# Whole first version of a pre-LN two-block GNN in raw Bass: edge-list setup, gather and one-hot segment sums, node updates, LayerNorms and row movement through DRAM

A Trainium2 kernel in raw Bass, reviewed for correctness before it was run.

## The reference

~~~python
import numpy as np
import jax
import jax.numpy as jnp
def _softmax(x, axis=-1):
    return jax.nn.softmax(x, axis=axis)
def _gelu(x):
    return jax.nn.gelu(x, approximate=True)
def _silu(x):
    return jax.nn.silu(x)
def _sigmoid(x):
    return jax.nn.sigmoid(x)
def _layernorm(x, axis=-1, eps=1e-05):
    m = jnp.mean(x, axis=axis, keepdims=True)
    v = jnp.var(x, axis=axis, keepdims=True)
    return (x - m) / jnp.sqrt(v + eps)
def _scatter_add(tgt, idx, src, axis=0):
    return tgt.at[idx].add(src)
def _segment_sum(src, seg, n):
    return jax.ops.segment_sum(src, seg, n)
kernel_name = 'mk_gnn_preln_d2_gnn_r8_708ed3'
def setup_inputs(seed: int=0):
    np.random.seed(seed)
    _w = jnp.asarray
    def _rec_inputs():
        import jax
        import jax.numpy as jnp
        _gk = jax.random.key(seed)
        x = -0.000202 + 1 * jax.random.normal(jax.random.fold_in(_gk, 1), (12500, 64), jnp.float32)
        src = jax.random.randint(jax.random.fold_in(_gk, 2), (200000,), 0, 12500, jnp.int32)
        dst = jax.random.randint(jax.random.fold_in(_gk, 3), (200000,), 0, 12500, jnp.int32)
        _o = jnp.argsort(dst, stable=True)
        src = src[_o]
        dst = dst[_o]
        edge_attr_64 = -8.16379e-05 + 0.999858 * jax.random.normal(jax.random.fold_in(_gk, 11), (200000, 64), jnp.float32)
        return (x, src, dst, edge_attr_64)
    x, src, dst, edge_attr_64 = _rec_inputs()
    def _L0_gnn_setup():
        import jax, jax.numpy as jnp
        import numpy as np
        N_NODES = 12500
        def sage_conv(x, src, dst, w_self, w_nei, b):
            agg = jax.ops.segment_sum(x[src], dst, num_segments=N_NODES)
            deg = jax.ops.segment_sum(jnp.ones((src.shape[0], 1), x.dtype), dst, num_segments=N_NODES)
            mean = agg / jnp.maximum(deg, 1.0)
            return x @ w_self + mean @ w_nei + b
        key = jax.random.key(seed)
        ks = jax.random.split(key, 12)
        d_in, d_hid, d_out = (64, 64, 64)
        E = 200000
        s = lambda d: 1.0 / np.sqrt(d)
        return {'x': jax.random.normal(ks[0], (N_NODES, d_in), jnp.float32), 'edge_index': jax.random.randint(ks[1], (2, E), 0, N_NODES, jnp.int64), 'w_self1': jax.random.normal(ks[2], (d_in, d_hid), jnp.float32) * s(d_in), 'w_nei1': jax.random.normal(ks[3], (d_in, d_hid), jnp.float32) * s(d_in), 'b1': jnp.zeros((d_hid,), jnp.float32), 'w_self2': jax.random.normal(ks[4], (d_hid, d_hid), jnp.float32) * s(d_hid), 'w_nei2': jax.random.normal(ks[5], (d_hid, d_hid), jnp.float32) * s(d_hid), 'b2': jnp.zeros((d_hid,), jnp.float32), 'w_self3': jax.random.normal(ks[6], (d_hid, d_out), jnp.float32) * s(d_hid), 'w_nei3': jax.random.normal(ks[7], (d_hid, d_out), jnp.float32) * s(d_hid), 'b3': jnp.zeros((d_out,), jnp.float32)}
    _L0_gnn_all = _L0_gnn_setup()
    _L0_gnn_in = {k: v for k, v in _L0_gnn_all.items() if k in ('w_self1', 'w_nei1', 'b1', 'w_self2', 'w_nei2', 'b2', 'w_self3', 'w_nei3', 'b3')}
    del _L0_gnn_all
    def _L1_gnn_setup():
        import jax, jax.numpy as jnp
        import numpy as np
        N = 12500
        E = 200000
        D = 64
        key = jax.random.key(seed)
        ks = jax.random.split(key, 6)
        scale = 1.0 / np.sqrt(3 * D)
        return {'h_e': jax.random.normal(ks[0], (N, D), dtype=jnp.float32), 'h_r': jax.random.normal(ks[1], (E, D), dtype=jnp.float32), 'W1': jax.random.normal(ks[2], (3 * D, D), dtype=jnp.float32) * scale, 'b1': jnp.zeros((D,), dtype=jnp.float32), 'W2': jax.random.normal(ks[3], (3 * D, D), dtype=jnp.float32) * scale, 'b2': jnp.zeros((D,), dtype=jnp.float32), 'edge_index': jax.random.randint(ks[4], (2, E), 0, N, dtype=jnp.int64)}
    _L1_gnn_all = _L1_gnn_setup()
    _L1_gnn_in = {k: v for k, v in _L1_gnn_all.items() if k in ('W1', 'b1', 'W2', 'b2')}
    del _L1_gnn_all
    return {'x': x, 'src': src, 'dst': dst, 'edge_attr_64': edge_attr_64, 'L0_gnn_w_self1': _L0_gnn_in['w_self1'], 'L0_gnn_w_nei1': _L0_gnn_in['w_nei1'], 'L0_gnn_b1': _L0_gnn_in['b1'], 'L0_gnn_w_self2': _L0_gnn_in['w_self2'], 'L0_gnn_w_nei2': _L0_gnn_in['w_nei2'], 'L0_gnn_b2': _L0_gnn_in['b2'], 'L0_gnn_w_self3': _L0_gnn_in['w_self3'], 'L0_gnn_w_nei3': _L0_gnn_in['w_nei3'], 'L0_gnn_b3': _L0_gnn_in['b3'], 'L1_gnn_W1': _L1_gnn_in['W1'], 'L1_gnn_b1': _L1_gnn_in['b1'], 'L1_gnn_W2': _L1_gnn_in['W2'], 'L1_gnn_b2': _L1_gnn_in['b2']}
def reference(x, src, dst, edge_attr_64, L0_gnn_w_self1, L0_gnn_w_nei1, L0_gnn_b1, L0_gnn_w_self2, L0_gnn_w_nei2, L0_gnn_b2, L0_gnn_w_self3, L0_gnn_w_nei3, L0_gnn_b3, L1_gnn_W1, L1_gnn_b1, L1_gnn_W2, L1_gnn_b2):
    import jax
    import jax.numpy as jnp
    def _L0_gnn_ref(x, edge_index, w_self1, w_nei1, b1, w_self2, w_nei2, b2, w_self3, w_nei3, b3):
        import jax, jax.numpy as jnp
        import numpy as np
        N_NODES = 12500
        def sage_conv(x, src, dst, w_self, w_nei, b):
            agg = jax.ops.segment_sum(x[src], dst, num_segments=N_NODES)
            deg = jax.ops.segment_sum(jnp.ones((src.shape[0], 1), x.dtype), dst, num_segments=N_NODES)
            mean = agg / jnp.maximum(deg, 1.0)
            return x @ w_self + mean @ w_nei + b
        src, dst = (edge_index[0], edge_index[1])
        h = jax.nn.relu(sage_conv(x, src, dst, w_self1, w_nei1, b1))
        h = jax.nn.relu(sage_conv(h, src, dst, w_self2, w_nei2, b2))
        h = sage_conv(h, src, dst, w_self3, w_nei3, b3)
        return h
    def _L1_gnn_ref(h_e, h_r, W1, b1, W2, b2, edge_index):
        import jax, jax.numpy as jnp
        import numpy as np
        N = 12500
        E = 200000
        D = 64
        src = edge_index[0]
        dst = edge_index[1]
        n = h_e.shape[0]
        deg = jax.ops.segment_sum(jnp.ones((src.shape[0],), h_e.dtype), dst, num_segments=n)
        inv_deg = (1.0 / jnp.maximum(deg, 1.0))[:, None]
        nbr_r = jax.ops.segment_sum(h_r, dst, num_segments=n) * inv_deg
        def layer(h, W, b):
            nbr_x = jax.ops.segment_sum(h[src], dst, num_segments=n) * inv_deg
            z = jnp.concatenate([h, nbr_x, nbr_r], axis=1)
            return jax.nn.relu(z @ W + b)
        h = layer(h_e, W1, b1)
        h = layer(h, W2, b2)
        return h
    edge_index = jnp.stack([src, dst])
    h = jnp.maximum(_layernorm(x, axis=-1), 0.0)
    x = x + _L0_gnn_ref(h, edge_index, L0_gnn_w_self1, L0_gnn_w_nei1, L0_gnn_b1, L0_gnn_w_self2, L0_gnn_w_nei2, L0_gnn_b2, L0_gnn_w_self3, L0_gnn_w_nei3, L0_gnn_b3)
    h = jnp.maximum(_layernorm(x, axis=-1), 0.0)
    x = x + _L1_gnn_ref(h, edge_attr_64, L1_gnn_W1, L1_gnn_b1, L1_gnn_W2, L1_gnn_b2, edge_index)
    return x
_drawn_inputs = setup_inputs
def setup_inputs(seed=0):
    import zlib
    import numpy as np
    out = dict(_drawn_inputs(seed))
    spreads = {'L0_gnn_b1': (0.0, 0.1),
     'L0_gnn_b2': (0.0, 0.1),
     'L0_gnn_b3': (0.0, 0.1),
     'L1_gnn_b1': (0.0, 0.32),
     'L1_gnn_b2': (0.0, 0.1)}
    factors = {}
    for name, (base, spread) in spreads.items():
        noise = np.random.default_rng([zlib.crc32(name.encode()), seed]).standard_normal(out[name].shape)
        drawn = base * np.exp(spread * noise) if base else spread * noise
        out[name] = jnp.asarray(drawn.astype(out[name].dtype))
    for name, factor in factors.items():
        out[name] = (out[name] * factor).astype(out[name].dtype)
    return out
~~~

## The kernel

A first version; none has passed the check yet.

The kernel runs three SAGE layers and two edge-conditioned layers, each block behind a LayerNorm with ReLU and a residual. Edges sorted by destination are cut into units of 512, and every unit sums into a 64-node window through one-hot matmuls fed by indirect gathers from a DRAM row table. Node features live transposed in two SBUF buffers that alternate between layers, while row-major copies go back to DRAM for the next gather. All five engines run their own loops, joined by counting semaphores with initial credits.

~~~python
from contextlib import ExitStack
import concourse.bass as bass
from concourse import mybir
F32 = mybir.dt.float32
I32 = mybir.dt.int32
U32 = mybir.dt.uint32
ALU = mybir.AluOpType
ACT = mybir.ActivationFunctionType
AX_X = mybir.AxisListType.X
P = 128
N = 12500
E = 200000
D = 64
EPS = 1e-05
NODES_PP = -(-N // P)
NPAD = P * NODES_PP
TILES = 4
UNIT = P * TILES
WIN = 64
UPG = 2
TPG = UPG * TILES
GROUPS = 196
UNITS = GROUPS * UPG
RING = 4
ITERS = GROUPS // RING
ZPIECE = -(-(N + WIN) // ITERS)
ZW = ITERS * ZPIECE
assert ZW >= NPAD and GROUPS % RING == 0 and UNITS * UNIT >= E
CH = 7
BODY = 2 * CH
BODIES = NODES_PP // BODY
CHUNKS = 2 * BODIES
TCOLS = CH * D
LAYERS = 5
FULL_BLOCKS = E // (P * UNIT)
TAIL_UNITS = UNITS - FULL_BLOCKS * P
TAIL_FULL = (E - FULL_BLOCKS * P * UNIT) // UNIT
TAIL_REST = E - (FULL_BLOCKS * P + TAIL_FULL) * UNIT
LAST_P = P - 1
LAST_NODES = N - LAST_P * NODES_PP
XSPLIT = 112
SUMS_CREDIT = 4
class Steps:
    def __init__(self, eng, sem):
        self.eng, self.sem, self.base, self.per, self.index, self.n = eng, sem, 0, 0, None, 0
    def enter(self, per, index):
        self.per, self.index, self.n = per, index, 0
    def leave(self, trips):
        self.base += self.per * trips
        self.per, self.index, self.n = 0, None, 0
    def done(self, ins):
        ins.then_inc(self.sem, 1)
        if self.index is None:
            self.base += 1
            self.eng.wait_ge(self.sem, self.base)
        else:
            self.n += 1
            self.eng.wait_ge(self.sem, self.base + self.per * self.index + self.n)
def program(nc, a, out):
    with ExitStack() as ctx:
        def sb(name, shape, dt=F32):
            return ctx.enter_context(nc.sbuf_tensor(name, shape, dt))
        def psum(name, shape):
            return ctx.enter_context(nc.psum_tensor(name, shape, F32))
        def sem(name):
            return ctx.enter_context(nc.semaphore(name))
        table = [nc.dram_tensor(f"table{i}", (NPAD, D), F32).ap() for i in range(2)]
        x1_dram = nc.dram_tensor("x1_rows", (NPAD, D), F32).ap()
        z = [sb(f"z{i}", [P, ZW]) for i in range(2)]
        rd = sb("rd", [P, ZW])
        src_t = sb("src_t", [P, UNITS * TILES])
        dst_t = sb("dst_t", [P, UNITS * TILES])
        msg = sb("msg", [P, RING, TPG, 2 * D])
        idx = sb("idx", [P, RING, TPG], U32)
        onehot = sb("onehot", [P, 2, TPG, WIN])
        xin = sb("xin", [P, BODY, D])
        cent = sb("cent", [P, BODY, D])
        vbuf = sb("vbuf", [P, BODY, D])
        hbuf = sb("hbuf", [P, 2, CH, D])
        mean = sb("mean", [P, BODY])
        var = sb("var", [P, BODY])
        std = sb("std", [P, BODY])
        eps = sb("eps", [P, 1])
        ident = sb("ident", [P, P])
        ones = sb("ones", [P, P])
        diag = sb("diag", [P, P])
        iota = sb("iota", [P, WIN])
        iota_r = sb("iota_r", [P, WIN])
        shift = sb("shift", [P, 1])
        zeros = sb("zeros", [P, ZPIECE])
        wcat = sb("wcat", [P, LAYERS, D])
        wr = sb("wr", [P, 2, D])
        bias_bc = sb("bias_bc", [P, LAYERS, D])
        bias_col = sb("bias_col", [D, LAYERS])
        dlow = sb("dlow", [P, 4])
        dhigh = sb("dhigh", [P, 4])
        dspan = sb("dspan", [P, 4])
        pspan = sb("pspan", [P, 1])
        span_i = sb("span_i", [1, 1], I32)
        base_f = sb("base_f", [1, UNITS])
        base_m = sb("base_m", [1, UNITS])
        base_i = sb("base_i", [1, UNITS], I32)
        RB = 4 * UNIT
        rows_i = [z[1][:, i * RB:(i + 1) * RB].bitcast(I32).rearrange("p (b e) -> p b e", b=4)
                  for i in range(2)]
        rows_f = [z[1][:, (2 + i) * RB:(3 + i) * RB].rearrange("p (b e) -> p b e", b=4) for i in range(2)]
        ps_sum = [psum(f"ps_sum{i}", [P, 2, UPG, WIN]) for i in range(2)]
        ps_node = [psum(f"ps_node{i}", [P, CH * D]) for i in range(2)]
        ps_hT = [psum(f"ps_hT{i}", [P, 512]) for i in range(2)]
        ps_tr = psum("ps_tr", [P, 1024])
        consts_loaded = sem("consts_loaded")
        rows_loaded = sem("rows_loaded")
        rows_padded = sem("rows_padded")
        pool_consts = sem("pool_consts")
        z_cleared = sem("z_cleared")
        rows_float = sem("rows_float")
        tr_ready = sem("tr_ready")
        tr_read = sem("tr_read")
        diag_ready = sem("diag_ready")
        rows_done = sem("rows_done")
        dve_steps = sem("dve_steps")
        round_steps = sem("round_steps")
        x_loaded = sem("x_loaded")
        x1_ready = sem("x1_ready")
        x1_stored = sem("x1_stored")
        centered = sem("centered")
        squared = sem("squared")
        var_ready = sem("var_ready")
        std_ready = sem("std_ready")
        normed = sem("normed")
        h_ready = sem("h_ready")
        hT_turned = sem("hT_turned")
        hT_placed = sem("hT_placed")
        stored = [sem(f"stored{i}") for i in range(2)]
        out_ready = sem("out_ready")
        out_stored = sem("out_stored")
        out_free = sem("out_free")
        idx_ready = sem("idx_ready")
        msg_ready = [sem(f"msg_ready{i}") for i in range(RING)]
        attr_ready = [sem(f"attr_ready{i}") for i in range(RING)]
        onehot_ready = sem("onehot_ready")
        summed = sem("summed")
        sums_added = sem("sums_added")
        base_ready = sem("base_ready")
        scaled = sem("scaled")
        node_ready = sem("node_ready")
        node_read = sem("node_read")
        hT_ready = sem("hT_ready")
        hT_read = sem("hT_read")
        r_scaled = sem("r_scaled")
        W_SAGE = [("L0_gnn_w_self1", "L0_gnn_w_nei1"), ("L0_gnn_w_self2", "L0_gnn_w_nei2"),
                  ("L0_gnn_w_self3", "L0_gnn_w_nei3")]
        W_EDGE = ["L1_gnn_W1", "L1_gnn_W2"]
        BIAS = ["L0_gnn_b1", "L0_gnn_b2", "L0_gnn_b3", "L1_gnn_b1", "L1_gnn_b2"]
        N_CONSTS = 2 * 3 + 2 * 2 + 2 * LAYERS
        N_ROWS = 6
        HT_STAGE = {0: 0, 1: 1, 3: 2}
        N_HT = 2 * CHUNKS
        LN_STAGE = {-1: 0, 2: 1}
        X_STAGE = {-1: 0, 2: 1, 4: 2}
        STORE_STAGE = {-1: 0, 0: 1, 1: 2, 2: 3, 3: 4}
        def rows_of(t):
            return t.rearrange("(p j) f -> p j f", j=NODES_PP)
        def by_node(buf, lo, hi, j):
            return buf[lo:hi, 0:NPAD].rearrange("k (p j) -> k p j", j=NODES_PP)[:, :, j]
        def by_places(buf, lo, hi, j, n):
            return buf[lo:hi, 0:NPAD].rearrange("k (p j) -> k p j", j=NODES_PP)[:, :, bass.ds(j, n)]
        def rounds_of(eng):
            eng.wait_ge(base_ready, 1)
            span = eng.value_load(span_i[0:1, 0:1], min_val=0, max_val=N)
            return eng.snap(span // WIN + 1, min_val=1, max_val=N // WIN + 1)
        block = ctx.enter_context(nc.Block())
        @block.sync
        def _(sp):
            for lst, name in ((0, "src"), (1, "dst")):
                full = FULL_BLOCKS * P * UNIT
                sp.dma_start(rows_i[lst][:, 0:FULL_BLOCKS, :],
                             a[name][0:full].rearrange("(b p e) -> p b e", p=P, e=UNIT)).then_inc(rows_loaded, 16)
            sp.wait_ge(rows_padded, 1)
            for lst, name in ((0, "src"), (1, "dst")):
                full = FULL_BLOCKS * P * UNIT
                rest = full + TAIL_FULL * UNIT
                sp.dma_start(rows_i[lst][0:TAIL_FULL, 3, :],
                             a[name][full:rest].rearrange("(p e) -> p e", e=UNIT)).then_inc(rows_loaded, 16)
                sp.dma_start(rows_i[lst][TAIL_FULL:TAIL_FULL + 1, 3, 0:TAIL_REST],
                             a[name][rest:E].rearrange("(p e) -> p e", p=1)).then_inc(rows_loaded, 16)
            def load_rows(layer):
                padded = layer == 4
                t = x1_dram if padded else a["x"]
                for k in range(BODIES):
                    body = X_STAGE[layer] * BODIES + k
                    if body > 0:
                        sp.wait_ge(centered if body <= 2 * BODIES else out_ready, body if body <= 2 * BODIES else 2 * (body - 2 * BODIES))
                    if layer == 2 and k > 0:
                        sp.wait_ge(x1_stored, 16 * k)
                    src = t[0:LAST_P * NODES_PP, :].rearrange("(p j) f -> p j f", j=NODES_PP)
                    js = slice(k * BODY, (k + 1) * BODY)
                    sp.dma_start(xin[0:XSPLIT, :, :], src[0:XSPLIT, js, :]).then_inc(x_loaded, 16)
                    sp.dma_start(xin[XSPLIT:LAST_P, :, :], src[XSPLIT:LAST_P, js, :]).then_inc(x_loaded, 16)
                    lo = LAST_P * NODES_PP + k * BODY
                    n = min(BODY, N - lo)
                    if n <= 0:
                        lo, n = 0, BODY
                    sp.dma_start(xin[LAST_P:P, 0:n, :], t[lo:lo + n, :].rearrange("(o j) f -> o j f", o=1)
                                 ).then_inc(x_loaded, 16)
                    if layer == 2:
                        sp.wait_ge(x1_ready, k + 1)
                        sp.dma_start(rows_of(x1_dram)[:, js, :], xin[:, :, :]).then_inc(x1_stored, 16)
                    if layer == 2 or layer == -1:
                        for b in range(2):
                            store_chunk(layer, k, b)
                    if layer == 4:
                        for b in range(2):
                            store_out(k, b)
            def store_chunk(layer, k, b):
                sp.wait_ge(h_ready, STORE_STAGE[layer] * CHUNKS + 2 * k + b + 1)
                sp.dma_start(rows_of(table[(layer + 1) % 2])[:, bass.ds(BODY * k + CH * b, CH), :],
                             hbuf[:, b, :, :]).then_inc(stored[b], 16)
            outs = [0]
            def store_out(k, b):
                q = 2 * k + b
                sp.wait_ge(out_ready, q + 1)
                dst = out[0:LAST_P * NODES_PP, :].rearrange("(p j) f -> p j f", j=NODES_PP)
                js = slice(q * CH, (q + 1) * CH)
                sp.dma_start(dst[0:XSPLIT, js, :], hbuf[0:XSPLIT, b, :, :]).then_inc(out_stored, 16)
                sp.dma_start(dst[XSPLIT:LAST_P, js, :], hbuf[XSPLIT:LAST_P, b, :, :]).then_inc(out_stored, 16)
                outs[0] += 32
                n = min(CH, LAST_NODES - q * CH)
                if n > 0:
                    lo = LAST_P * NODES_PP + q * CH
                    sp.dma_start(out[lo:lo + n, :].rearrange("(o j) f -> o j f", o=1),
                                 hbuf[LAST_P:P, b, 0:n, :]).then_inc(out_stored, 16)
                    outs[0] += 16
                sp.wait_ge(out_stored, outs[0])
                sp.sem_inc(out_free, 1)
            load_rows(-1)
            for n, (ws, wn) in enumerate(W_SAGE):
                sp.dma_start(wcat[0:D, n, :], a[ws]).then_inc(consts_loaded, 16)
                sp.dma_start(wcat[D:P, n, :], a[wn]).then_inc(consts_loaded, 16)
            for n, w in enumerate(W_EDGE):
                sp.dma_start(wcat[:, 3 + n, :], a[w][0:P, :]).then_inc(consts_loaded, 16)
                sp.dma_start(wr[0:D, n, :], a[w][P:P + D, :]).then_inc(consts_loaded, 16)
            for n, w in enumerate(BIAS):
                sp.dma_start(bias_bc[:, n, :], a[w].rearrange("(o f) -> o f", o=1).to_broadcast([P, D])
                             ).then_inc(consts_loaded, 16)
                sp.dma_start(bias_col[:, n:n + 1], a[w].rearrange("(f o) -> f o", o=1)
                             ).then_inc(consts_loaded, 16)
            rounds = rounds_of(sp)
            def attr_group(it, g, i):
                sp.wait_ge(summed, 4 * it + g + 1)
                static = isinstance(i, int)
                for_last = static and (RING * i + g) * UPG >= FULL_BLOCKS * P + TAIL_FULL
                e0 = (RING * i + g) * (UPG * UNIT)
                dst = msg[:, g, :, 0:D]
                if for_last:
                    sp.dma_start(dst[0:TAIL_REST // TILES, 0:TILES, :],
                                 a["edge_attr_64"][E - TAIL_REST:E, :].rearrange("(p j) f -> p j f", j=TILES)
                                 ).then_inc(attr_ready[g], 32)
                    return
                rows = a["edge_attr_64"][bass.ds(e0, UPG * UNIT), :]
                for u in range(UPG):
                    sp.dma_start(dst[:, u * TILES:(u + 1) * TILES, :],
                                 rows[u * UNIT:(u + 1) * UNIT, :].rearrange("(p j) f -> p j f", j=TILES)
                                 ).then_inc(attr_ready[g], 16)
            with sp.Fori(0, rounds) as r:
                with sp.Fori(0, ITERS - 1) as i:
                    for g in range(RING):
                        attr_group(r * ITERS + i, g, i)
                for g in range(RING):
                    attr_group(r * ITERS + (ITERS - 1), g, ITERS - 1)
            for layer in range(LAYERS):
                if layer in (2, 4):
                    load_rows(layer)
                else:
                    with sp.Fori(0, BODIES) as k:
                        for b in range(2):
                            store_chunk(layer, k, b)
            sp.wait_ge(x1_stored, 16 * BODIES)
            for b in range(2):
                sp.wait_ge(stored[b], 16 * BODIES * len(STORE_STAGE))
        @block.gpsimd
        def _(pool):
            pool.memset(ident[:], 0.0).then_inc(pool_consts, 1)
            pool.memset(ones[:], 1.0).then_inc(pool_consts, 1)
            pool.wait_ge(pool_consts, 2)
            pool.affine_select(out=ident[:], in_=ident[:], compare_op=ALU.not_equal, fill=1.0, base=0,
                               pattern=[[-1, P]], channel_multiplier=1).then_inc(pool_consts, 1)
            pool.iota(iota[:], [[1, WIN]], base=0, channel_multiplier=0,
                      allow_small_or_imprecise_dtypes=True).then_inc(pool_consts, 1)
            pool.memset(zeros[:], 0.0).then_inc(pool_consts, 1)
            pool.memset(eps[:], EPS).then_inc(pool_consts, 1)
            pool.wait_ge(pool_consts, 6)
            pool.memset(wr[D:P, :, :], 0.0).then_inc(pool_consts, 1)
            pool.wait_ge(pool_consts, 7)
            pool.memset(z[0][D:P, :], 0.0).then_inc(z_cleared, 1)
            pool.wait_ge(z_cleared, 1)
            pool.memset(rd[:], 0.0).then_inc(z_cleared, 1)
            pool.wait_ge(z_cleared, 2)
            pool.wait_ge(rows_done, 1)
            pool.memset(z[1][0:D, :], 0.0).then_inc(z_cleared, 1)
            pool.wait_ge(z_cleared, 3)
            rounds = rounds_of(pool)
            for layer in range(LAYERS):
                for b in range(2):
                    pool.wait_ge(stored[b], 16 * BODIES * (layer + 1))
                pool.nop(nofuse=True)
                with pool.Fori(0, rounds) as r:
                    with pool.Fori(0, ITERS) as i:
                        it = (rounds * layer + r) * ITERS + i
                        for g in range(RING):
                            pool.wait_ge(idx_ready, 4 * it + g + 1)
                            pool.nop(nofuse=True)
                            for t in range(TPG):
                                pool.indirect_dma_start(
                                    out=msg[:, g, t, D:2 * D], out_offset=None,
                                    in_=table[layer % 2][:, :],
                                    in_offset=bass.IndirectOffsetOnAxis(ap=idx[:, g, t:t + 1], axis=0),
                                ).then_inc(msg_ready[g], 16)
        @block.tensor
        def _(pe):
            pe.sem_inc(summed, RING)
            pe.wait_ge(pool_consts, 7)
            turned = 0
            for lst in range(2):
                for blk in range(4):
                    n = P if blk < FULL_BLOCKS else TAIL_UNITS
                    if turned == 0:
                        pe.wait_ge(rows_float, 1)
                    if turned == 4:
                        pe.wait_ge(rows_float, 2)
                    if turned >= 2:
                        pe.wait_ge(tr_read, turned - 1)
                    for j in range(TILES):
                        last = nc.tensor.transpose(
                            ps_hT[turned % 2][:, j * P:j * P + n],
                            rows_f[lst][0:n, blk, :].rearrange("s (p j) -> s p j", j=TILES)[:, :, j],
                            ident[0:n, 0:n])
                    last.then_inc(tr_ready, 1)
                    turned += 1
            for blk in range(4):
                n = P if blk < FULL_BLOCKS else TAIL_UNITS
                pe.wait_ge(diag_ready, blk + 1)
                nc.tensor.matmul(ps_tr[:, blk * P:blk * P + n], ones[0:n, :], diag[0:n, 0:n],
                                 start=True, stop=True).then_inc(tr_ready, 1)
            nc.tensor.transpose(ps_tr[0:1, 512:512 + P], pspan[:, 0:1], ident[:]).then_inc(tr_ready, 1)
            placed = [0]
            def turn_body(layer, k):
                for b in range(2):
                    q = LN_STAGE[layer] * CHUNKS + 2 * k + b
                    pe.wait_ge(h_ready, STORE_STAGE[layer] * CHUNKS + 2 * k + b + 1)
                    pe.wait_ge(hT_placed, q + 1)
                    pe.nop(nofuse=True)
                    for j in range(CH):
                        last = nc.tensor.transpose(ps_tr[0:D, j * P:(j + 1) * P], hbuf[:, b, j, :], ident[:])
                    last.then_inc(hT_turned, 1)
            pe.wait_ge(base_ready, 1)
            turn_body(-1, 0)
            with pe.Fori(1, BODIES) as k:
                turn_body(-1, k)
            rounds = rounds_of(pe)
            pe.wait_ge(consts_loaded, 16 * N_CONSTS)
            for layer in range(LAYERS):
                cur = layer % 2
                lo = 0 if layer == 0 else D
                with pe.Fori(0, rounds) as r:
                    with pe.Fori(0, ITERS) as i:
                        it = (rounds * layer + r) * ITERS + i
                        for g in range(RING):
                            n = 4 * it + g
                            ps = ps_sum[g % 2]
                            pe.wait_ge(onehot_ready, n + 1)
                            pe.wait_ge(sums_added, 2 * n + 2)
                            pe.wait_ge(msg_ready[g], 16 * TPG * (it + 1))
                            if layer == 0:
                                pe.wait_ge(attr_ready[g], 32 * (it + 1))
                            for u in range(UPG):
                                for j in range(TILES if layer == 0 else 0):
                                    nc.tensor.matmul(ps[:, 1, u, :], ones[:, :], onehot[:, g % 2, u * TILES + j, :],
                                                     start=j == 0, stop=j == TILES - 1)
                                for j in range(TILES):
                                    t = u * TILES + j
                                    if layer == 0:
                                        to, what = ps[:, 0, u, :], msg[:, g, t, :]
                                    else:
                                        to, what = ps[D:P, 0, u, :], msg[:, g, t, D:2 * D]
                                    last = nc.tensor.matmul(to, what, onehot[:, g % 2, t, :],
                                                            start=j == 0, stop=j == TILES - 1)
                            last.then_inc(summed, 1)
                if layer in (1, 2, 4):
                    pe.wait_ge(hT_read, 2 + N_HT * (HT_STAGE[layer - 1] + 1))
                else:
                    pe.wait_ge(hT_placed, 1 + CHUNKS * (LN_STAGE[-1 if layer == 0 else 2] + 1))
                for k in range(BODIES):
                    for b in range(2):
                        m = CHUNKS * layer + 2 * k + b
                        pe.wait_ge(scaled, m + 1)
                        pe.wait_ge(node_read, m + 1)
                        for j in range(CH):
                            o = ps_node[b][:, j * D:(j + 1) * D]
                            at = BODY * k + (CH * b + j)
                            last = nc.tensor.matmul(o, by_node(z[cur], 0, P, at), wcat[:, layer, :],
                                                    start=True, stop=layer < 3)
                            if layer >= 3:
                                last = nc.tensor.matmul(o, by_node(rd, 0, D, at), wr[0:D, layer - 3, :],
                                                        start=False, stop=True)
                        last.then_inc(node_ready, 1)
                    if layer == 2:
                        turn_body(layer, k)
                if layer in HT_STAGE:
                    with pe.Fori(0, N_HT // 2) as k:
                        for b in range(2):
                            m = N_HT * HT_STAGE[layer] + 2 * k + b
                            cols = bass.ds(2 * TCOLS * k + TCOLS * b, TCOLS)
                            pe.wait_ge(hT_read, m + 1)
                            last = nc.tensor.matmul(ps_hT[b][0:D, 0:TCOLS], wcat[:, layer, :], z[cur][:, cols],
                                                    start=True, stop=layer < 3)
                            if layer >= 3:
                                last = nc.tensor.matmul(ps_hT[b][0:D, 0:TCOLS], wr[:, layer - 3, :], rd[:, cols],
                                                        start=False, stop=True)
                            last.then_inc(hT_ready, 1)
        @block.vector
        def _(dve):
            dve.sem_inc(out_free, 2)
            steps = Steps(dve, dve_steps)
            dve.sem_inc(sums_added, SUMS_CREDIT)
            dve.sem_inc(node_read, 2)
            nc.vector.memset(rows_i[0][0:TAIL_UNITS, 3, :], 0)
            nc.vector.memset(rows_i[1][0:TAIL_UNITS, 3, :], N).then_inc(rows_padded, 1)
            nc.vector.memset(dlow[:], 0.0)
            steps.done(nc.vector.memset(dhigh[:], 0.0))
            dve.wait_ge(rows_loaded, 16 * N_ROWS)
            for lst in range(2):
                nc.vector.tensor_copy(rows_f[lst][:, 0:FULL_BLOCKS, :], rows_i[lst][:, 0:FULL_BLOCKS, :])
                nc.vector.tensor_copy(rows_f[lst][0:TAIL_UNITS, 3, :], rows_i[lst][0:TAIL_UNITS, 3, :]
                                      ).then_inc(rows_float, 1)
            for lst, to in ((0, src_t), (1, dst_t)):
                for blk in range(4):
                    n = P if blk < FULL_BLOCKS else TAIL_UNITS
                    dve.wait_ge(tr_ready, 4 * lst + blk + 1)
                    cols = to[:, blk * UNIT:blk * UNIT + n * TILES].rearrange("p (s j) -> p j s", j=TILES)
                    last = nc.vector.tensor_copy(
                        cols, ps_hT[(4 * lst + blk) % 2][:].rearrange("p (j s) -> p j s", j=TILES)[:, :, 0:n])
                    last.then_inc(tr_read, 1)
            dve.wait_ge(rows_float, 2)
            for at, op in ((dlow, ALU.min), (dhigh, ALU.max)):
                nc.vector.tensor_reduce(at[:, 0:FULL_BLOCKS], rows_f[1][:, 0:FULL_BLOCKS, :], AX_X, op)
                last = nc.vector.tensor_reduce(at[0:TAIL_UNITS, 3:4], rows_f[1][0:TAIL_UNITS, 3, :], AX_X, op)
            last.then_inc(rows_done, 1)
            dve.wait_ge(rows_done, 1)
            steps.done(nc.vector.tensor_tensor(dspan[:], dhigh[:], dlow[:], ALU.subtract))
            steps.done(nc.vector.tensor_reduce(pspan[:, 0:1], dspan[:], AX_X, ALU.max))
            for blk in range(4):
                n = P if blk < FULL_BLOCKS else TAIL_UNITS
                if blk:
                    dve.wait_ge(tr_ready, 8 + blk)
                else:
                    dve.wait_ge(pool_consts, 7)
                nc.vector.tensor_scalar(diag[0:n, 0:n], ident[0:n, 0:n], dlow[0:n, blk:blk + 1], None,
                                        ALU.mult).then_inc(diag_ready, 1)
            dve.wait_ge(tr_ready, 13)
            by_unit = dst_t[:].rearrange("p (s j) -> p s j", j=TILES)
            nc.vector.tensor_tensor(by_unit, by_unit, ps_tr[:, 0:UNITS].unsqueeze(2).to_broadcast([P, UNITS, TILES]),
                                    ALU.subtract)
            steps.done(nc.vector.tensor_copy(base_f[:], ps_tr[0:1, 0:UNITS]))
            steps.done(nc.vector.tensor_reduce(shift[0:1, 0:1], ps_tr[0:1, 512:512 + P], AX_X, ALU.max))
            nc.vector.tensor_copy(span_i[:], shift[0:1, 0:1]).then_inc(base_ready, 1)
            def layernorm(layer, k):
                body = LN_STAGE[layer] * BODIES + k
                if layer == -1:
                    dve.wait_ge(x_loaded, 48 * (k + 1))
                steps.done(nc.vector.tensor_reduce(mean[:], xin[:], AX_X, ALU.add))
                steps.done(nc.vector.tensor_scalar(mean[:], mean[:], 1.0 / D, None, ALU.mult))
                if not (isinstance(body, int) and body == 0):
                    dve.wait_ge(h_ready, STORE_STAGE[layer] * CHUNKS + 2 * k)
                nc.vector.tensor_tensor(cent[:], xin[:], mean[:].unsqueeze(2).to_broadcast([P, BODY, D]),
                                        ALU.subtract).then_inc(centered, 1)
                dve.wait_ge(squared, body + 1)
                nc.vector.tensor_reduce(var[:], vbuf[:], AX_X, ALU.add).then_inc(var_ready, 1)
                dve.wait_ge(std_ready, body + 1)
                steps.done(nc.vector.reciprocal(mean[:], std[:]))
                nc.vector.tensor_tensor(cent[:], cent[:], mean[:].unsqueeze(2).to_broadcast([P, BODY, D]),
                                        ALU.mult).then_inc(normed, 1)
            layernorm(-1, 0)
            steps.leave(0)
            with dve.Fori(1, BODIES) as k:
                steps.enter(3, k - 1)
                layernorm(-1, k)
            steps.leave(BODIES - 1)
            rounds = rounds_of(dve)
            dve.wait_ge(z_cleared, 3)
            dve.wait_ge(consts_loaded, 16 * N_CONSTS)
            for layer in range(LAYERS):
                cur, nxt = layer % 2, (layer + 1) % 2
                steps.done(nc.vector.memset(shift[:], 0.0))
                with dve.Fori(0, rounds) as r:
                    rnd = rounds * layer + r
                    nc.vector.tensor_scalar(iota_r[:], iota[:], shift[:, 0:1], None, ALU.add)
                    nc.vector.tensor_scalar(base_m[:], base_f[:], shift[0:1, 0:1], float(N),
                                            ALU.add, ALU.min).then_inc(round_steps, 1)
                    dve.wait_ge(round_steps, 2 * rnd + 1)
                    nc.vector.tensor_scalar(shift[:], shift[:], float(WIN), None, ALU.add)
                    nc.vector.tensor_copy(base_i[:], base_m[:]).then_inc(round_steps, 1)
                    dve.wait_ge(round_steps, 2 * rnd + 2)
                    dve.nop(nofuse=True)
                    with dve.Fori(0, ITERS) as i:
                        _, bases = nc.values_load_multi_w_load_instructions(
                            base_i[0:1, bass.ds(RING * UPG * i, RING * UPG)], engines=[mybir.EngineType.DVE],
                            min_val=0, max_val=N, skip_runtime_bounds_check_because="held at N above")
                        for g in range(RING):
                            n = 4 * (rnd * ITERS + i) + g
                            dsts = dst_t[:, bass.ds(RING * TPG * i + TPG * g, TPG)]
                            nc.vector.tensor_tensor(
                                onehot[:, g % 2, :, :], dsts.unsqueeze(2).to_broadcast([P, TPG, WIN]),
                                iota_r[:].unsqueeze(1).to_broadcast([P, TPG, WIN]), ALU.is_equal
                            ).then_inc(onehot_ready, 1)
                            dve.wait_ge(summed, RING + n + 1)
                            for u in range(UPG):
                                dve.wait_ge(sums_added, SUMS_CREDIT + 2 * n + u)
                                cols = bass.ds(bases[g * UPG + u], WIN)
                                to = [(z[cur], D, P, 0)]
                                if layer == 0:
                                    to += [(rd, D, P, 1), (rd, 0, D, 0), (z[1], 0, D, 1)]
                                for buf, lo, hi, kind in to:
                                    last = nc.vector.tensor_tensor(buf[lo:hi, cols], buf[lo:hi, cols],
                                                                   ps_sum[g % 2][lo:hi, kind, u, :], ALU.add)
                                last.then_inc(sums_added, 1)
                dve.wait_ge(sums_added, rounds * (2 * GROUPS * (layer + 1)) + SUMS_CREDIT)
                dve.nop(nofuse=True)
                if layer == 0:
                    steps.done(nc.vector.tensor_scalar(rd[D:P, :], rd[D:P, :], 1.0, None, ALU.max))
                    steps.done(nc.vector.reciprocal(rd[D:P, :], rd[D:P, :]))
                if layer == 4:
                    for b in range(2):
                        dve.wait_ge(stored[b], 16 * BODIES * len(STORE_STAGE))
                with dve.Fori(0, BODIES) as k:
                    if layer == 2:
                        steps.enter(3, k)
                    for b in range(2):
                        at = BODY * k + CH * b
                        means = by_places(z[cur], D, P, at, CH)
                        nc.vector.tensor_tensor(means, means, by_places(rd, D, P, at, CH), ALU.mult
                                                ).then_inc(scaled, 1)
                    for b in range(2):
                        m = CHUNKS * layer + 2 * k + b
                        v = vbuf[:, b * CH:(b + 1) * CH, :]
                        dve.wait_ge(node_ready, m + 1)
                        if layer < 4:
                            dve.wait_ge(h_ready, CHUNKS * (layer + 1) + 2 * k + (b - 1 if layer != 2 else 0))
                        ins = nc.vector.tensor_tensor(
                            v, ps_node[b][:].rearrange("p (c f) -> p c f", f=D),
                            bias_bc[:, layer, :].unsqueeze(1).to_broadcast([P, CH, D]), ALU.add)
                        ins.then_inc(node_read, 1)
                        if layer == 4:
                            dve.wait_ge(node_read, 2 + m + 1)
                            dve.wait_ge(out_free, 2 * k + b + 1)
                            if b == 0:
                                dve.wait_ge(x_loaded, 48 * (2 * BODIES + k + 1))
                            nc.vector.scalar_tensor_tensor(
                                out=hbuf[:, b, :, :], in0=v, scalar=0.0, in1=xin[:, b * CH:(b + 1) * CH, :],
                                op0=ALU.max, op1=ALU.add).then_inc(out_ready, 1)
                    if layer == 2:
                        dve.wait_ge(node_read, 2 + CHUNKS * layer + 2 * k + 2)
                        dve.wait_ge(x_loaded, 48 * (BODIES + k + 1))
                        ins = nc.vector.tensor_tensor(xin[:], xin[:], vbuf[:], ALU.add)
                        ins.then_inc(x1_ready, 1)
                        dve.wait_ge(x1_ready, k + 1)
                        layernorm(2, k)
                if layer == 2:
                    steps.leave(BODIES)
                if layer == 0:
                    steps.done(nc.vector.tensor_scalar(z[1][0:D, :], z[1][0:D, :], 1.0, None, ALU.max))
                    steps.done(nc.vector.reciprocal(z[1][0:D, :], z[1][0:D, :]))
                    nc.vector.tensor_tensor(rd[0:D, :], rd[0:D, :], z[1][0:D, :], ALU.mult).then_inc(r_scaled, 1)
        @block.scalar
        def _(act):
            act.sem_inc(hT_read, 2)
            act.sem_inc(hT_placed, 1)
            act.wait_ge(pool_consts, 7)
            def layernorm(layer, k):
                body = LN_STAGE[layer] * BODIES + k
                act.wait_ge(centered, body + 1)
                nc.scalar.activation(vbuf[:], cent[:], ACT.Square).then_inc(squared, 1)
                act.wait_ge(var_ready, body + 1)
                nc.scalar.activation(std[:], var[:], ACT.Sqrt, bias=eps[:, 0:1], scale=1.0 / D
                                     ).then_inc(std_ready, 1)
                act.wait_ge(normed, body + 1)
                for b in range(2):
                    relu_chunk(layer, k, b, cent)
                for b in range(2):
                    q = LN_STAGE[layer] * CHUNKS + 2 * k + b
                    act.wait_ge(hT_turned, q + 1)
                    nc.scalar.copy(
                        by_places(z[(layer + 1) % 2], 0, D, BODY * k + CH * b, CH).rearrange("f p j -> f j p"),
                        ps_tr[0:D, 0:CH * P].rearrange("f (j p) -> f j p", j=CH)).then_inc(hT_placed, 1)
            def relu_chunk(layer, k, b, src):
                before = STORE_STAGE[layer] * BODIES + k
                if not (isinstance(before, int) and before == 0):
                    act.wait_ge(stored[b], 16 * before)
                nc.scalar.activation(hbuf[:, b, :, :], src[:, b * CH:(b + 1) * CH, :], ACT.Relu
                                     ).then_inc(h_ready, 1)
            layernorm(-1, 0)
            with act.Fori(1, BODIES) as k:
                layernorm(-1, k)
            rounds = rounds_of(act)
            for layer in range(LAYERS):
                cur, nxt = layer % 2, (layer + 1) % 2
                with act.Fori(0, rounds) as r:
                    with act.Fori(0, ITERS) as i:
                        it = (rounds * layer + r) * ITERS + i
                        for g in range(RING):
                            act.wait_ge(summed, 4 * it + g + 1)
                            nc.scalar.copy(idx[:, g, :], src_t[:, bass.ds(RING * TPG * i + TPG * g, TPG)]
                                           ).then_inc(idx_ready, 1)
                        if layer < 4:
                            nc.scalar.copy(z[nxt][D:P, bass.ds(ZPIECE * i, ZPIECE)], zeros[D:P, :])
                if layer < 4:
                    with act.Fori(0, BODIES) as k:
                        if layer == 2:
                            layernorm(layer, k)
                        else:
                            for b in range(2):
                                act.wait_ge(node_read, 2 + CHUNKS * layer + 2 * k + b + 1)
                                relu_chunk(layer, k, b, vbuf)
                if layer in HT_STAGE:
                    if layer == 0:
                        act.wait_ge(r_scaled, 1)
                    with act.Fori(0, N_HT // 2) as k:
                        for b in range(2):
                            m = N_HT * HT_STAGE[layer] + 2 * k + b
                            act.wait_ge(hT_ready, m + 1)
                            nc.scalar.activation(z[nxt][0:D, bass.ds(2 * TCOLS * k + TCOLS * b, TCOLS)],
                                                 ps_hT[b][0:D, 0:TCOLS], ACT.Relu,
                                                 bias=bias_col[:, layer:layer + 1]).then_inc(hT_read, 1)
_INS = ["x", "src", "dst", "edge_attr_64", "L0_gnn_w_self1", "L0_gnn_w_nei1", "L0_gnn_b1", "L0_gnn_w_self2",
        "L0_gnn_w_nei2", "L0_gnn_b2", "L0_gnn_w_self3", "L0_gnn_w_nei3", "L0_gnn_b3", "L1_gnn_W1", "L1_gnn_b1",
        "L1_gnn_W2", "L1_gnn_b2"]
def kernel(**inputs):
    import numpy as np
    import concourse.bacc as bacc
    from concourse.bass_utils import run_bass_kernel_spmd
    nc = bacc.Bacc("TRN2", target_bir_lowering=False, num_devices=1)
    arrays, aps = {}, {}
    for name in _INS:
        v = np.ascontiguousarray(inputs[name])
        arrays[f"in_{name}"] = v
        aps[name] = nc.dram_tensor(f"in_{name}", v.shape, mybir.dt.from_np(v.dtype), kind="ExternalInput").ap()
    out = nc.dram_tensor("out_0", (N, D), F32, kind="ExternalOutput").ap()
    program(nc, aps, out)
    r = run_bass_kernel_spmd(nc, [arrays], core_ids=[0])
    return r.results[0]["out_0"]
~~~

## The check

The check is the build for the chip, then a run in the instruction-level simulator with its race detector on. The run must end, and the outputs must be finite and agree with the reference within bounds. The ways it can end:

A. it passes
B. a data race: two accesses to the same memory (SBUF, PSUM or DRAM) that nothing orders, a PSUM bank conflict among them
C. a semaphore race: a wait that different increments can meet, or an increment or clear that is not ordered with a wait and can change what the wait sees
D. deadlock or hang: instructions wait on each other for ever, whether the build finds the cycle, the simulator stops, or the run times out
E. NaN or inf turns up in an output or on the way
F. wrong values: finite, but they differ from the reference by more than the check allows
G. a read of memory that was never written or still holds another tile's data, or an access out of bounds
H. the build refuses the kernel: no space, an operand or instruction that the hardware rules do not allow, or a check of the builder such as low-precision accumulation
I. the chip stops the program with an error

## The review, before the run

**Space.** SBUF comes to about 209.7 KB per partition: three 50,372-byte buffers, `msg` at 16,384 and the rest small. That is under the limit of about 208 KiB. PSUM needs exactly eight banks if each tensor gets its own.

**Setup.**
- `rows_i` and `rows_f` lie inside `z[1]`. The pool clears `z[1][0:D]` after `rows_done`. DVE raises that after waiting for `tr_ready` 8, so the PE transposes are finished too.
- The tail has 6 full units, 320 edges and one empty unit. Padding is src 0 and dst 12500, so it lands in column 12500. The highest window ends at 12564, inside `ZW` = 12593.
- `src_t` and `dst_t` are filled completely: 3·512 + 32 = 1568 columns.
- `diag` reuse waits for `tr_ready` 8+blk. Count 13 covers the span transpose.

**Gather and sum loop.**
- `summed` starts at 4, so `4 * it + g + 1` means that slot g's previous group is done. This protects `msg`, `idx` and the attribute half.
- `msg_ready[g]` gets 8·16 per trip and `attr_ready[g]` gets 32. The final partial load adds 32 in one DMA. Each wait needs the full total.
- PE waits `sums_added >= 2n+2` with credit 4, so group n-2 has left its bank. Accumulation groups in one bank run one after another.
- Attribute bytes not loaded in the last group are stale but finite, and they go to a padding node.

**Node phase.**
- `scaled`, `node_ready`, and `node_read` with credit 2 advance 14 per layer and match their waits.
- `vbuf` reuse waits for `h_ready` at 14(layer+1)+2k+b-1. Layer 2 waits at +2k.
- `hbuf` reuse waits on `stored[b]`, and on `hT_turned` where PE reads it.
- ACT clears `z[nxt][D:P]` only after its previous layer's waits prove that PE has finished with that buffer.
- `r_scaled` guards `z[1][0:D]` before the first transposed output overwrites it.
- `Steps` counts three per LayerNorm body, which matches its three `done` calls.

**Deadlock and initialisation.** Following SP, DVE, ACT, PE and Pool through layers 0, 2 and 4 gives no cycle. `table`, `x1_dram`, `rd`, `wr` and both z halves are written before they are read.

**Numerics.** Deviations are squared after the mean is subtracted. Degrees and indices are small integers, exact in fp32. The order of ReLU, bias and residual follows the reference.

**Least trusted: `xin` and `x1_dram` between layers 2 and 4.** In layer 2, SP stores `xin` to `x1_dram` with `.then_inc(x1_stored, 16)`, seven times. Before reloading `xin`, it waits only under `if layer == 2 and k > 0: sp.wait_ge(x1_stored, 16 * k)`. The largest value waited for is therefore 96, which covers stores 0 to 5.

Store 6 brings the count to 112. The only wait for 112 is `sp.wait_ge(x1_stored, 16 * BODIES)`, after `load_rows(4)`.

In `load_rows(4)` with k = 0, `body` is 14, so SP waits for `centered` 14. That count shows that DVE has read `xin`. It says nothing about the outgoing DMA. The load then writes `xin` while store 6 may formally still be reading it.

Later, k = 6 reads `x1_dram` columns 84..97, which store 6 wrote. The waits on `out_ready` and `x_loaded` do not carry that store's completion either.

Layer 3 observes `stored[b]`, raised by later DMAs on the same SP queue. The Trainium skill's DMA page says that DMAs on one queue or engine are not ordered by it, and that only the completion semaphore is. Time separates the accesses widely, so values would probably be right. A happens-before detector should still report the pair, unless it treats the queue as FIFO.

Smaller doubts are the 32-count DMA increment and PSUM bank padding.

Chances: A 24%, B 56%, C 3%, D 3%, E 1%, F 3%, G 2%, H 7%, I 1%.

Forecast: B

## The result

The version passed the check.

## Why

The pass is the deciding fact: build, run, race detector and comparison all came out clean. No earlier try or cut-down run is shown, so the reasons below come from the code.

**Store 6 of `x1_dram`.** No line waits for `x1_stored` 112 before `load_rows(4)` reloads `xin`. There is still a chain.
- After that store, SP issues the two layer-2 `store_chunk` DMAs of body 6. They raise each `stored[b]` to 4·7·16 = 448.
- In layer 3 ACT runs `act.wait_ge(stored[b], 16 * before)`, with `before` = 28 at k = 0. Only then does it raise the `h_ready` counts that SP needs for its layer-3 stores. SP reaches `load_rows(4)` after those.
- The x1 store and the chunk stores both have 128 partitions outermost on both sides, so each uses all 16 DMA engines.
- The Trainium skill's page on DMA bandwidth and descriptors says that an engine's semaphore write lands only after every earlier write from that engine. A full `stored[b]` therefore covers store 6, and its reads of `xin` as well.

A chunk store split over fewer engines would not have given this cover. Which rule the detector applies is not shown.

**Window sums.** Adjacent windows overlap, so the additions must not overtake each other. `dve.wait_ge(sums_added, SUMS_CREDIT + 2 * n + u)` makes each unit wait for the one before. PE's `pe.wait_ge(sums_added, 2 * n + 2)` means, with credit 4, that group n-2 has left its PSUM buffer.

**Ring slots.** PE starts `summed` at 4. The waits at `4 * it + g + 1` in SP and ACT then mean that the slot's previous group is finished. `msg_ready[g]` and `attr_ready[g]` are waited at their full totals, so partial DMA counts cannot satisfy them.

**`vbuf` and `hbuf`.** In layers 0, 1 and 3, chunk b of body k waits for `h_ready` at base + 2k + b - 1, from k = 1 on exactly the count at which the same slot's previous reader finished. One less would allow an overwrite. Layer 2 uses base + 2k, the count at which both ReLU chunks of the previous body are done; the Square's use of `vbuf` is covered by DVE's wait on `squared`.

**Shared `z[1]` and `rd`.** The lower half of `z[1]` holds degrees until `r_scaled`, and ACT waits for it before writing new features there. The wide matmul multiplies zeros in `wr[D:P]` by `rd[D:P]`. The `ALU.max` with 1.0 before the reciprocal keeps those factors finite. Without it, an isolated node would give 0·inf.

**Accumulation.** Groups sharing a PSUM buffer run one after another, so a new `start` clears no open sum.

**Not settled.** About 16 edges reach each node, so 512 sorted edges span about 32 nodes and `rounds` is almost surely 1. A second round was probably not run. The bank placement of the PSUM tensors is not printed either; the pass shows only that no conflict was reported.

## On a chip

The pass leaves open whether store 6 has always landed before the layer-4 reload on silicon. The strongly ordered semaphore write described on the Trainium skill's DMA page, together with the 128-partition shapes in the code, supports that it has. Nothing shown covers a chip run, and the measured accuracy of `Sqrt` on the chip would enter the LayerNorms there.

## The review in hindsight

The review forecast B and was wrong. The failing step was "The waits on `out_ready` and `x_loaded` do not carry that store's completion either", with `stored[b]` set aside because "DMAs on one queue or engine are not ordered by it". It did look past the missing direct wait on `x1_stored` to `stored[b]`, but it did not check what that later DMA's full count proves.

The same skill page says that the semaphore increment is strongly ordered behind every earlier write of that engine. Its example of a limit is a later DMA that uses fewer engines; it also warns that DMAs in flight on one semaphore can fill each other's counts, and that sharing a queue or engine is no substitute for a wait on the first DMA's semaphore. The 448 is the total of every store issued on `stored[b]` by then, so no other DMA can fill it. Here `rows_of(x1_dram)[:, js, :]` and the `store_chunk` destination both begin with 128 partitions, so all 16 engines take part in each.

ACT's wait for 448 in layer 3 and SP's `h_ready` waits then carry the fact to SP. Reading those lines with real counts would have shown an ordering for the place before any run, though not which rule the detector applies. The review did observe that no line waits for 112 in time, and it left room for a detector that treats the queue as FIFO. Its counts for the other semaphores held up.

## What to carry to other kernels

When a DMA's own semaphore is not waited on, ask whether a later DMA's full count covers it before calling a race. On trn2 the increment lands behind every earlier write of the same engine, so cover of the whole earlier DMA, for two DMAs on the same queue as here, needs the later DMA to come behind the earlier one on every engine that the earlier one used. Work out the engine count from the slowest dimension of size above 1 on both sides, check that partial increments of other DMAs cannot reach the count waited for, then follow that count through the other engines to the reuse. Such cover is an inference to check; a wait on the first DMA's own semaphore is the ordering that the DMA page gives a kernel author, and a new kernel should use it.
